# A change to a kernel

A Trainium2 kernel in raw Bass. Each change is traced through the code before it is run; then its result is given, and at the end why.

## The inputs

From the reference program:

~~~python
kernel_name = 'mk_flamingo_gated_d1_seqx_r2_3cc987'
~~~

The reference program's inputs, by name, type and shape:

~~~text
x: float32 [8, 512, 1024]
ctx_2048: float32 [8, 512, 1024]
g_xattn: float32 [1]
g_ffn: float32 [1]
L0_xattn_time_decay: float32 [1024]
L0_xattn_time_first: float32 [1024]
L0_ffn_w1: float32 [4096, 1024]
L0_ffn_b1: float32 [4096]
L0_ffn_w2: float32 [1024, 4096]
L0_ffn_b2: float32 [1024]
~~~

## The kernel

This version passes the check below. Parts that the changes do not touch are left out, as marked.

~~~python
import concourse.bass as bass
from concourse import mybir
from contextlib import ExitStack
F32 = mybir.dt.float32
BF16 = mybir.dt.bfloat16
ALU = mybir.AluOpType
ACT = mybir.ActivationFunctionType
AX = mybir.AxisListType.X
RMAX = bass.bass_isa.ReduceOp.max
class Chain:
    def __init__(self, eng, sem):
        self.eng, self.sem, self.base, self.n = eng, sem, 0, 0
# ... lines 13 to 29 left out
    def sync(self):
        self.eng.wait_ge(self.sem, self.base + self.n)
def ge(eng, sem, value):
    if not isinstance(value, int) or value > 0:
        eng.wait_ge(sem, value)
def flamingo_wkv_ffn(nc, x, ctx, g_xattn, g_ffn, time_decay, time_first, w1, b1, w2, b2, out):
    NB, T, D = x.shape
    I = w1.shape[0]
    P = 128
    NT = T // P
    NC = D // P
    NI = I // P
    HALF = D // 2
    CH = NC // 2
    NTB = NB
    G0 = 4
# ... lines 46 to 50 left out
    QMAX, QEPS, LNEPS = 127.0, 1e-8, 1e-5
# ... lines 52 to 56 left out
    def batch_view(t, b):
        return t[bass.ds(b, 1)].rearrange("o (t p) c -> p (o t) c", p=P)
    with ExitStack() as es:
        def sb(name, shape, dt):
            return es.enter_context(nc.sbuf_tensor(name, shape, dt))
        def sem(name):
            return es.enter_context(nc.semaphore(name))
# ... lines 64 to 66 left out
        def words(at, n):
            return arena[:, at:at + n]
        def x_at(b):
            return arena[:, bass.ds(A_W + b * XS, XS)].rearrange("p (t c) -> p t c", t=NT)
        V = [words(i * 2048, 2048).rearrange("p (t c) -> p t c", t=NT) for i in range(4)]
        EK = [words(8192 + i * 2048, 2048).rearrange("p (t c) -> p t c", t=NT) for i in range(2)]
        S_W = T + 2
        STATE = words(12288, 2 * S_W).rearrange("p (a s) -> p a s", a=2)
        ND = [words(13320 + i * 1024, 1024).rearrange("p (a s) -> p a s", a=2) for i in range(2)]
# ... lines 76 to 84 stand in the diff
        W1B = [words(X[4] + 2048 + i * 512, 512).bitcast(BF16) for i in range(2)]
        W1S = [words(a, 512).bitcast(BF16).rearrange("p (c i) -> p c i", c=NC)
               for a in (X[4] + 3072, X[4] + 3584, X[6], X[6] + 512)]
        W2F = words(X[5], I)
        HF = [words(X[4] + i * 2048, 2048) for i in range(4)]
        W2B = [words(X[6] + 1024 + i * 512, 512).bitcast(BF16) for i in range(2)]
        SROW = words(X[6] + 2048, D)
        BROW = words(X[6] + 3072, D)
# ... lines 93 to 97 left out
        w1T0 = sb("w1T0", [P, G0, NC, P], BF16)
        qb = sb("qb", [P, 2, D], BF16)
        identf = sb("identf", [P, P], F32)
        identb = sb("identb", [P, P], BF16)
        hmax = sb("hmax", [P, G0 * NTB + (NI - G0) * NG], F32)
# ... lines 103 to 110 stand in the diff
        cols = sb("cols", [P, 2 * NC + NI], F32)
        td, tf_, b1c = cols[:, 0:NC], cols[:, NC:2 * NC], cols[:, 2 * NC:2 * NC + NI]
        am1, sw1, iw1, sc1 = (sb(n, [P, 2 * G0], F32) for n in ("am1", "sw1", "iw1", "sc1"))
        am2, sw2 = (sb(n, [P, NC], F32) for n in ("am2", "sw2"))
        dec, eu, lsc, lbi = (sb(n, [P, NC], F32) for n in ("dec", "eu", "lsc", "lbi"))
        one = sb("one", [P, 24], F32)
        g2, tg = one[:, 0:2], one[:, 2:4]
        eps_c, magic_c = one[:, 4:5], one[:, 5:6]
        amr, ams, y0, y1, y2c, isx, sx = (one[:, i:i + 1] for i in range(6, 13))
        hmr, hms, sh, ish, tsh, iw2 = (one[:, i:i + 1] for i in range(13, 19))
        psum = es.enter_context(nc.psum_tensor("psum", [P, 8, 512], F32))
        def bank(k):
            return psum[:, k, :]
# ... lines 124 to 137 stand in the diff
        x2_st, x2_st7 = sem("x2_st"), sem("x2_st7")
        v2_ready, r2_ready, am_ready, amr_ready, ylog_ready, q_coef = (
            sem(n) for n in ("v2_ready", "r2_ready", "am_ready", "amr_ready", "ylog_ready", "q_coef"))
        xn_ready, qb_ready, xq_T, xq_ready = (sem(n) for n in ("xn_ready", "qb_ready", "xq_T", "xq_ready"))
        mm1, gelu, h_max = sem("mm1"), sem("gelu"), sem("h_max")
        h_st = [sem(f"h_st{i}") for i in range(4)]
        w1_ld = [sem(f"w1_ld{i}") for i in range(2)]
        w1_inv, w1_b, w1_T = sem("w1_inv"), sem("w1_b"), sem("w1_T")
        w2_ld = sem("w2_ld")
        w2_inv, w2_b, w2_T, w2_ready = (sem(n) for n in ("w2_inv", "w2_b", "w2_T", "w2_ready"))
        sw2_st, srow_ld, brow_ld = sem("sw2_st"), sem("srow_ld"), sem("brow_ld")
        hm_ready, hmr_ready, h_coef, srow_ok, brow_ok = (
            sem(n) for n in ("hm_ready", "hmr_ready", "h_coef", "srow_ok", "brow_ok"))
        hf_ld = [sem(f"hf_ld{i}") for i in range(4)]
        hn_ready, hq_ready, mm2 = (sem(n) for n in ("hn_ready", "hq_ready", "mm2"))
        x2b_ld = [sem(f"x2b_ld{i}") for i in range(2)]
        x2b_ok, o_ready = sem("x2b_ok"), sem("o_ready")
        o_st = [sem(f"o_st{i}") for i in range(2)]
        dve_own, act_own = sem("dve_own"), sem("act_own")
        act_stat, pool_own = sem("act_stat"), sem("pool_own")
        act_steps, pool_steps, dve_steps = sem("act_steps"), sem("pool_steps"), sem("dve_steps")
        RAMP_GELU = G0 * NTB
        LAST = NB - 1
        AHEAD = NT + 2
        with nc.Block() as block:
            @block.sync
            def _(sp):
                def load_x(b, par):
                    sp.dma_start(x_at(b), batch_view(x, b)).then_inc(x_ld[par], 16)
                    load_v(b, par)
                def load_v(b, par):
# ... lines 169 to 186 stand in the diff
                    sp.dma_start(batch_view(x2_dram, b), x_at(b)).then_inc(done, 16)
                def next_load(b, par):
                    sp.wait_ge(kv_T, NC * (b + 1))
                    load_x(b + 2, par)
                next_load(0, 0)
                with sp.Fori(0, 2) as it:
                    for k in range(2):
                        b = 2 * it + 1 + k
                        store_x2(b - 1, x2_st)
                        next_load(b, (1 + k) % 2)
# ... lines 197 to 202 stand in the diff
                    sp.wait_ge(gelu, G0 * (tb + 1))
                    for i in range(G0):
                        sp.dma_start(h_dram[bass.ds(2 * tb, 2), :, i, :].rearrange("t p s -> p t s"),
                                     h_ramp(tb)[:, i, :].rearrange("p (t s) -> p t s", t=2)
                                     ).then_inc(h_st[k], 16)
                for tb in range(NTB - 1):
                    store_ramp(tb, tb % 4)
                    if tb == 4:
                        for m in (4, 5):
                            sp.dma_start(W1F[m % 2], w1[m * P:(m + 1) * P, :]).then_inc(w1_ld[m % 2], 16)
# ... lines 213 to 296 left out
            def _(pool):
# ... lines 298 to 305 left out
                def round_weights(dst, src, inv, done):
                    own(nc.gpsimd.tensor_scalar(src, src, inv, MAGIC, ALU.mult, ALU.add))
                    pool.sem_inc(pool_steps, 1)
                    nc.gpsimd.tensor_scalar(dst, src, 1.0, -MAGIC, ALU.mult, ALU.add).then_inc(done, 1)
                def ekv(b, gen, par, hf, tiles):
                    pool.wait_ge(v_ld[2 * par + hf], 16 * gen)
                    for t in tiles:
                        pool.wait_ge(ek_ready, NC * b + NT * hf + t + 1)
                        v = V[2 * par + hf][:, t, :]
                        nc.gpsimd.tensor_tensor(v, v, EK[hf][:, t, :], ALU.mult).then_inc(ekv_ready, 1)
                def divide(n, s):
                    pool.wait_ge(recip, n + 1)
                    nd = ND[s % 2]
                    nc.gpsimd.tensor_tensor(nd[:, 0, :], nd[:, 0, :], nd[:, 1, :], ALU.mult).then_inc(y_ready, 1)
                def batch(b, gen, gen_next, par, last):
                    for s in range(NC):
                        if s < 2:
                            ekv(b, gen, par, 1, (2 * s, 2 * s + 1))
# ... lines 324 to 333 stand in the diff
                    batch(2 * it + 2, it + 2, it + 2, 0, False)
                batch(LAST, NB // 2, None, 1, True)
                pool.wait_ge(am_ready, 1)
                nc.gpsimd.partition_all_reduce(ams, amr, P, RMAX).then_inc(amr_ready, 1)
                def round_w1(m, slot, k):
                    pool.wait_ge(w1_inv, m + 1)
                    ge(pool, w1_T, m - 1)
                    pool.sem_inc(pool_steps, 1)
                    round_weights(W1B[slot], W1F[slot], iw1[:, G0 + k:G0 + k + 1], w1_b)
                def round_w2(u, r, slot, k):
                    pool.wait_ge(w2_inv, r + 1)
                    ge(pool, w2_T, u - 1)
                    pool.sem_inc(pool_steps, 1)
# ... lines 347 to 378 left out
            def _(act):
                own = Chain(act, act_own)
                stat = Lagged(act, act_stat)
                def apart():
                    act.sem_inc(act_steps, 1)
                def x_sums(b, gen, par, tiles):
                    act.wait_ge(x_ld[par], 16 * gen)
                    for t in tiles:
                        k = stat.slot()
                        apart()
                        stat.count(nc.scalar.activation(qb[:, k, :], x_at(b)[:, t, :], ACT.Identity, scale=-1.0 / D,
                                                        accum_out=nm[:, NT * par + t:NT * par + t + 1]))
                def x_squares(b, par, tiles):
                    for t in tiles:
                        c = NT * par + t
                        k = stat.slot()
                        apart()
                        stat.count(nc.scalar.activation(qb[:, k, :], x_at(b)[:, t, :], ACT.Square, bias=nm[:, c:c + 1],
# ... lines 397 to 403 stand in the diff
                def exp_k(b, par, hf, tiles):
                    act.wait_ge(x_coef, b + 1)
                    ge(act, kv_T, NC * (b - 1) + CH * (hf + 1))
                    apart()
                    for t in tiles:
                        c = NT * par + t
                        nc.scalar.activation(EK[hf][:, t, :], x_at(b)[:, t, hf * HALF:(hf + 1) * HALF], ACT.Exp,
                                             scale=rstd[:, c:c + 1], bias=kb[:, c:c + 1]).then_inc(ek_ready, 1)
                def x2_sums(b, tiles):
                    act.wait_ge(x2_ready, NC * (b + 1))
                    for t in tiles:
                        k = stat.slot()
                        apart()
                        stat.count(nc.scalar.activation(qb[:, k, :], x_at(b)[:, t, :], ACT.Identity, scale=-1.0 / D,
                                                        accum_out=nm2[:, bass.ds(NT * b + t, 1)]))
                def x2_square(b, t):
                    stat.sync()
                    if t:
                        act.wait_ge(x2_max, NT * b + t)
                    apart()
                    nc.scalar.activation(SQ, x_at(b)[:, t, :].rearrange("p (a s) -> p a s", a=2), ACT.Square,
                                         bias=nm2[:, bass.ds(NT * b + t, 1)],
                                         accum_out=ss2[:, bass.ds(NT * b + t, 1)]).then_inc(x2_sq, 1)
                def reciprocal(n, s):
                    den = ND[s % 2][:, 1, :]
                    act.wait_ge(nd_ready, n + 1)
                    own(nc.scalar.activation(den, den, ACT.Ln, scale=lsc[:, s:s + 1]))
                    nc.scalar.activation(den, den, ACT.Exp, scale=-1.0, bias=lbi[:, s:s + 1]).then_inc(recip, 1)
                def batch(b, gen_next, par, first, last):
                    for s in range(NC):
                        reciprocal(NC * b + s, s)
                        if s < 2:
                            exp_k(b, par, 1, (2 * s, 2 * s + 1))
                        if s == 0 and not last:
                            x_sums(b + 1, gen_next, 1 - par, ACT_TILES)
                        if s == 1 and not last:
                            x_squares(b + 1, 1 - par, ACT_TILES)
                        if s == 2 and not first:
                            x2_sums(b - 1, (0, 1, 2))
                        if s == 2 and not last:
                            x_rsqrt(b + 1, 1 - par)
                        if s == 3 and not first:
                            x2_sums(b - 1, (3,))
                        if s == 4 and not last:
# ... lines 448 to 458 stand in the diff
                own(nc.scalar.activation(dec[:, :], td[:, :], ACT.Exp))
                nc.scalar.activation(dec[:, :], dec[:, :], ACT.Exp, scale=-1.0).then_inc(const_ok, 1)
                nc.scalar.activation(eu[:, :], tf_[:, :], ACT.Exp).then_inc(const_ok, 1)
                own(nc.scalar.activation(lsc[:, :], lbi[:, :], ACT.Exp))
                exp_k(0, 0, 0, range(NT))
                batch(0, 1, 0, True, False)
# ... lines 465 to 478 stand in the diff
                act.wait_ge(amr_ready, 2)
                own(nc.scalar.activation(y0, ams, ACT.Ln))
# ... lines 481 to 485 left out
                def ramp_gelu(tb, i):
                    act.wait_ge(mm1, G0 * tb + i + 1)
                    apart()
                    nc.scalar.activation(h_ramp(tb)[:, i, :], bank(i), ACT.Gelu, scale=sc1[:, i:i + 1],
                                         bias=b1c[:, i:i + 1]).then_inc(gelu, 1)
                act.wait_ge(x2_st, 16 * 7)
                act.wait_ge(x2_st7, 16)
# ... lines 493 to 498 stand in the diff
                        normalise(NT * tb + i + AHEAD)
                for tb in (NTB - 2, NTB - 1):
# ... lines 501 to 504 left out
                def group_gelu(q, jj, tg):
# ... lines 506 to 508 left out
                    act.wait_ge(h_st[tg], 2 * 16 * G0 + 16 * (j - G0))
# ... lines 510 to 526 left out
            def _(dve):
# ... lines 528 to 542 left out
                def residual(b, n, s):
                    dve.wait_ge(y_T, n + 1)
                    xs = x_at(b)[:, :, s * P:(s + 1) * P]
                    nc.vector.scalar_tensor_tensor(out=xs, in0=bank(4 + s % 2).rearrange("p (t c) -> p t c", t=NT),
                                                   scalar=tg[:, 0:1], in1=xs, op0=ALU.mult, op1=ALU.add
                                                   ).then_inc(x2_ready, 1)
# ... lines 549 to 553 left out
                def x_coefs(b, par):
                    c = slice(NT * par, NT * par + NT)
                    dve.wait_ge(x_r0, b + 1)
                    own(nc.vector.tensor_scalar(rt[:, c], ss[:, c], 1.0 / D, LNEPS, ALU.mult, ALU.add))
# ... lines 558 to 580 stand in the diff
                                            ).then_inc(x2_max, 1)
                def batch(b, gen_next, par, first, last):
                    for s in range(NC):
                        n = NC * b + s
                        scan(n, s)
                        if s >= 2:
                            residual(b, n - 2, s - 2)
# ... lines 588 to 651 stand in the diff
                    tb_x = arena[:, bass.ds(A_W + k * D, D)]
# ... lines 653 to 664 stand in the diff
                    round_x(k + 2, 2)
# ... lines 666 to 682 stand in the diff
                round_x(3, 3)
# ... lines 684 to 701 stand in the diff
                    nc.vector.tensor_copy(W1S[slot], bank_t(6 + slot % 2)).then_inc(w1_ready, 1)
                def prep_w2(r):
                    dve.wait_ge(w2_ld, 16 * (r + 1))
                    c = bass.ds(r, 1)
                    own(nc.vector.tensor_reduce(am2[:, c], W2F, axis=AX, op=ALU.max, apply_absolute_value=True))
                    w_scales_last = w_scales(am2[:, c], sw2[:, c], iw2)
                    w_scales_last.then_inc(w2_inv, 1)
                W2_LINKS = 2
# ... lines 710 to 725 stand in the diff
                    nc.vector.tensor_reduce(hmax[:, bass.ds(RAMP_GELU + g, 1)], HST[tg_], axis=AX, op=ALU.max,
                                            apply_absolute_value=True).then_inc(h_max, 1)
                def turn_dve(q, jj, last):
# ... lines 729 to 746 left out
                with dve.Fori(1, NQ - 1) as q:
                    own.enter(G0 * W1_LINKS + W2_LINKS, q - 1)
# ... lines 749 to 754 stand in the diff
                nc.vector.tensor_reduce(hmr, hmax[:, :], axis=AX, op=ALU.max).then_inc(hm_ready, 1)
                dve.wait_ge(hmr_ready, 1)
# ... lines 757 to 764 stand in the diff
                        dve.wait_ge(mm2, 2 * (B - 1))
                    nc.vector.tensor_scalar(HQ[par][:, 8 * k:8 * k + 8, :],
                                            HF[k].rearrange("p (i s) -> p i s", i=8), -MAGIC, None, ALU.add
                                            ).then_inc(hq_ready, 1)
                def finish(B, tt):
                    dve.wait_ge(mm2, 2 * B + tt + 1)
                    own(nc.vector.tensor_tensor(T2B[tt].rearrange("p (a s) -> p a s", a=2),
                                                psum[:, 2 * tt:2 * tt + 2, :],
                                                SROW.rearrange("p (a s) -> p a s", a=2), ALU.mult))
                    dve.wait_ge(x2b_ok, 2 * B + tt + 1)
# ... lines 775 to 780 stand in the diff
                finish(0, 0)
                finish(0, 1)
                with dve.Fori(0, (NB2 - 2) // 2) as it:
                    own.enter(4, it)
# ... lines 785 to 794 left out
            def _(pe):
                def transposes(dst, src, n, ident):
                    for i in range(n):
# ... lines 798 to 809 stand in the diff
                        pe.wait_ge(ekv_ready, NC * b + NT * (hf + 1))
                    ge(pe, nd_ready, n - 1)
                    for a, src in enumerate((V[2 * par + hf], EK[hf])):
                        last = transposes(lambda t: bank(2 * (c % 2) + a)[:, t * P:(t + 1) * P],
                                          lambda t: src[:, t, cc * P:(cc + 1) * P], NT, identf[:, :])
                    last.then_inc(kv_T, 1)
# ... lines 816 to 820 left out
                def batch(b, par, first, last):
                    for s in range(NC):
                        if s < NC - 1:
                            kv_transpose(b, par, s + 1)
                        elif not last:
# ... lines 826 to 843 stand in the diff
                    pe.wait_ge(w1_ready, G0 + m - 1)
                    transposes(lambda c: bank_t(6 + slot)[:, c, :], lambda c: W1B[slot][:, c * P:(c + 1) * P], NC,
                               identb[:, :]).then_inc(w1_T, 1)
                def ramp_product(tb, i):
                    ge(pe, gelu, G0 * (tb - 1) + i + 1)
                    for c in range(NC):
                        last = nc.tensor.matmul(bank(i), w1T0[:, i, c, :], xqT(tb)[:, c, :],
                                                start=(c == 0), stop=(c == NC - 1))
                    last.then_inc(mm1, 1)
                def ramp(tb, more):
                    pe.wait_ge(xq_ready, NT * (tb + 1))
# ... lines 855 to 869 stand in the diff
                ramp(NTB - 1, False)
                def w2_transpose(u, slot):
                    pe.wait_ge(w2_b, u + 1)
                    ge(pe, w2_ready, u - 1)
                    transposes(lambda c: bank_t(4 + slot)[:, c, :], lambda c: W2B[slot][:, c * P:(c + 1) * P], NC,
                               identb[:, :]).then_inc(w2_T, 1)
                def group_product(q, jj, tg_):
                    j = G0 * q + jj
                    g = NG * (j - G0) + tg_
                    if tg_ == 0:
                        pe.wait_ge(w1_ready, j + 1)
                    pe.wait_ge(gelu, RAMP_GELU + g - 1)
                    for c in range(NC):
                        for h in range(2):
                            last = nc.tensor.matmul(bank(2 * (tg_ % 2) + h), W1S[jj][:, c, :],
# ... lines 885 to 903 left out
                def block_product(B, par):
                    for tt in range(2):
                        ge(pe, o_ready, 2 * (B - 1) + tt + 1)
                        for i in range(NI):
                            if tt == 0 and i % 8 == 0:
                                pe.wait_ge(hq_ready, 4 * B + i // 8 + 1)
                            for h in range(2):
                                last = nc.tensor.matmul(bank(2 * tt + h), HQ[par][:, i, tt * P:(tt + 1) * P],
# ... lines 912 to 938 left out
~~~

## The check

Each version is built for the chip and then run in the instruction-level simulator with its race detector on. The run must end, and the outputs must be finite and agree with the reference within bounds. A version can fail by a data race, a semaphore race, a deadlock, NaN or inf, wrong values, a read of memory that it has not written, or a refusal by the build. The simulator fills memory that was never written with NaN and refuses most reads of bytes that still belong to an earlier tile. The race detector takes semaphore waits and drains, with what follows from them, as order. Queue order serves between TensorE's matmuls and transposes, except in the row-tile case below; on another engine it does not order a compute instruction's write after an earlier compute instruction's read, whatever the distance. It also counts as data races, when nothing orders them, two engines on one PSUM bank and 32-partition quadrant, reads included; two matmuls from different row tiles of one tiling mode into one bank and quadrant; and two Pool instructions in which different Q7 cores both read or both write the same 16 partitions, the cores being counted from each operand's start partition. A wait on an engine's compute instruction covers its earlier compute instructions. Most reads of SBUF or PSUM bytes last written under another tensor's name are refused, padding included.

## Change 1, to the kernel above

~~~diff
--- before.py
+++ after.py
@@ -76,9 +76,9 @@
         def xqT(tb):
             return arena[:, bass.ds(tb * 2048, 2048)].bitcast(BF16).rearrange("p (c s) -> p c s", c=NC)
         HQ = [words(i * 4096, 4096).bitcast(BF16).rearrange("p (i s) -> p i s", i=NI) for i in range(2)]
+        W1F0 = [words(i * D, D) for i in range(G0)]
+        W1B0 = [words(8192 + i * 512, 512).bitcast(BF16) for i in range(G0)]
         X = [A_W + b * XS for b in range(NB)]
-        W1F0 = [words(X[7] + i * D, D) for i in range(G0)]
-        W1B0 = [words(X[6] + i * 512, 512).bitcast(BF16) for i in range(G0)]
         ROWS = words(X[6] + 2048, P)
         W2T = words(X[0], 4 * XS).bitcast(BF16).rearrange("p (i h) -> p i h", i=NI)
         W1F = [words(X[4] + i * D, D) for i in range(2)]
@@ -103,8 +103,8 @@
         nm, ss, lv, rstd, rt, kb = (sb(n, [P, 2 * NT], F32) for n in
                                         ("nm", "ss", "lv", "rstd", "rt", "kb"))
         DVE_TILES, ACT_TILES = range(NT // 2), range(NT // 2, NT)
-        bns = sb("bns", [P, len(DVE_TILES), 12], F32)
-        bnm = sb("bnm", [P, len(DVE_TILES), 2], F32)
+        bns = sb("bns", [P, NT, 12], F32)
+        bnm = sb("bnm", [P, NT, 2], F32)
         NTT = NB * NT
         nm2, ss2, mx2, rs2, tq2, qs, qo = (sb(n, [P, NTT], F32) for n in
                                            ("nm2", "ss2", "mx2", "rs2", "tq2", "qs", "qo"))
@@ -124,14 +124,18 @@
         def bank_t(k):
             return psum[:, k, :].bitcast(BF16).rearrange("p (c i) -> p c i", c=NC)
         SQ = psum[:, 6:8, :]
+        SQ_LAST = (SQ, psum[:, 4:6, :])
         ident_f, ident_ok = sem("ident_f"), sem("ident_ok")
         const_ld, rows_zero, rows_T, w1a_ld = sem("const_ld"), sem("rows_zero"), sem("rows_T"), sem("w1a_ld")
+        g_ld = sem("g_ld")
+        x0_ld = [sem(f"x0_ld{t}") for t in range(NT)]
         x_ld = [sem(f"x_ld{i}") for i in range(2)]
         v_ld = [sem(f"v_ld{i}") for i in range(4)]
-        memset_ok, const_dve, const_ok = sem("memset_ok"), sem("const_dve"), sem("const_ok")
+        tanh_ok, memset_ok, const_dve, const_ok = sem("tanh_ok"), sem("memset_ok"), sem("const_dve"), sem("const_ok")
         w1a_inv, w1a_b, w1a_t, w1_ready = sem("w1a_inv"), sem("w1a_b"), sem("w1a_t"), sem("w1_ready")
         bn_ready, x_r0, x_coef = sem("bn_ready"), sem("x_r0"), sem("x_coef")
-        ek_ready, ekv_ready = sem("ek_ready"), sem("ekv_ready")
+        ek_ready, ekv_ready, ekv_dve = sem("ek_ready"), sem("ekv_ready"), sem("ekv_dve")
+        bn2_ready = sem("bn2_ready")
         kv_T, scans, nd_ready, recip, y_ready, y_T, x2_ready = (
             sem(n) for n in ("kv_T", "scans", "nd_ready", "recip", "y_ready", "y_T", "x2_ready"))
         x2_sq, x2_max = sem("x2_sq"), sem("x2_max")
@@ -169,18 +173,19 @@
                     for hf in range(2):
                         sp.dma_start(V[2 * par + hf], batch_view(ctx, b)[:, :, hf * HALF:(hf + 1) * HALF]
                                      ).then_inc(v_ld[2 * par + hf], 16)
-                sp.dma_start(x_at(0), batch_view(x, 0)).then_inc(x_ld[0], 16)
-                for i in range(G0):
-                    sp.dma_start(W1F0[i], w1[i * P:(i + 1) * P, :]).then_inc(w1a_ld, 16)
-                load_v(0, 0)
+                def load_x0(t):
+                    sp.dma_start(x_at(0)[:, t, :], x[0, t * P:(t + 1) * P, :]).then_inc(x0_ld[t], 16)
+                load_x0(0)
+                for i, g in enumerate((g_xattn, g_ffn)):
+                    sp.dma_start(g2[:, i:i + 1], g.rearrange("(a n) -> a n", a=1).to_broadcast([P, 1])
+                                 ).then_inc(g_ld, 16)
+                for t in range(1, NT):
+                    load_x0(t)
                 sp.wait_ge(rows_zero, 1)
                 sp.dma_start(ROWS[0:NC, :], time_decay.rearrange("(c p) -> c p", p=P)).then_inc(const_ld, 16)
                 sp.dma_start(ROWS[NC:2 * NC, :], time_first.rearrange("(c p) -> c p", p=P)).then_inc(const_ld, 16)
                 sp.dma_start(ROWS[2 * NC:2 * NC + NI, :], b1.rearrange("(i p) -> i p", p=P)).then_inc(const_ld, 16)
-                sp.dma_start(g2[:, 0:1], g_xattn.rearrange("(a n) -> a n", a=1).to_broadcast([P, 1])
-                             ).then_inc(const_ld, 16)
-                sp.dma_start(g2[:, 1:2], g_ffn.rearrange("(a n) -> a n", a=1).to_broadcast([P, 1])
-                             ).then_inc(const_ld, 16)
+                load_v(0, 0)
                 load_x(1, 1)
                 def store_x2(b, done):
                     sp.wait_ge(x2_ready, NC * (b + 1))
@@ -197,6 +202,9 @@
                 store_x2(4, x2_st)
                 next_load(5, 1)
                 store_x2(5, x2_st)
+                sp.wait_ge(kv_T, NC * LAST)
+                for i in range(G0):
+                    sp.dma_start(W1F0[i], w1[i * P:(i + 1) * P, :]).then_inc(w1a_ld, 16)
                 store_x2(6, x2_st)
                 store_x2(7, x2_st7)
                 def store_ramp(tb, k):
@@ -324,10 +332,12 @@
                         if s in (5, 6) and not last:
                             ekv(b + 1, gen_next, 1 - par, 0, (2 * s - 10, 2 * s - 9))
                         divide(NC * b + s, s)
-                for i in range(G0):
-                    pool.wait_ge(w1a_inv, i + 1)
-                    round_weights(W1B0[i], W1F0[i], iw1[:, i:i + 1], w1a_b)
-                ekv(0, 1, 0, 0, range(NT))
+                        if last and s >= CH:
+                            i = s - CH
+                            pool.wait_ge(w1a_inv, i + 1)
+                            pool.wait_ge(kv_T, NC * LAST + CH)
+                            round_weights(W1B0[i], W1F0[i], iw1[:, i:i + 1], w1a_b)
+                ekv(0, 1, 0, 0, (0, 1))
                 batch(0, 1, 1, 0, False)
                 with pool.Fori(0, (NB - 2) // 2) as it:
                     batch(2 * it + 1, it + 1, it + 2, 1, False)
@@ -397,7 +407,8 @@
                                                         accum_out=ss[:, c:c + 1]))
                 def x_rsqrt(b, par):
                     c = slice(NT * par, NT * par + NT)
-                    stat.sync()
+                    if not isinstance(b, int) or b > 0:
+                        stat.sync()
                     act.wait_ge(bn_ready, b + 1)
                     own(nc.scalar.activation(lv[:, c], ss[:, c], ACT.Ln, scale=1.0 / D, bias=eps_c))
                     nc.scalar.activation(rstd[:, c], lv[:, c], ACT.Exp, scale=-0.5).then_inc(x_r0, 1)
@@ -448,11 +459,9 @@
                             exp_k(b + 1, 1 - par, 0, range(NT))
                         if s in (3, 4, 5, 6) and not first:
                             x2_square(b - 1, s - 3)
-                act.wait_ge(const_ld, 80)
-                own(nc.scalar.activation(tg, g2, ACT.Tanh))
+                act.wait_ge(g_ld, 32)
+                nc.scalar.activation(tg, g2, ACT.Tanh).then_inc(tanh_ok, 1)
                 nc.scalar.preload_act_table_set("natural_log_exp_and_others")
-                x_sums(0, 1, 0, ACT_TILES)
-                x_squares(0, 0, ACT_TILES)
                 act.wait_ge(memset_ok, 1)
                 x_rsqrt(0, 0)
                 act.wait_ge(const_dve, 1)
@@ -465,14 +474,22 @@
                 with act.Fori(0, (NB - 2) // 2) as it:
                     own.enter(2 * (NC + 1), it)
                     stat.enter(2 * (2 * len(ACT_TILES) + NT), it)
-                    batch(2 * it + 1, it + 2, 1, False, False)
+                    batch(2 * it + 1, it + 1, 1, False, False)
                     batch(2 * it + 2, it + 2, 0, False, False)
                 own.leave((NB - 2) // 2)
                 stat.leave((NB - 2) // 2)
                 batch(LAST, None, 1, False, True)
-                x2_sums(LAST, range(NT))
+                x2_sums(LAST, (0,))
+                stat.sync()
                 for t in range(NT):
-                    x2_square(LAST, t)
+                    c = NT * LAST + t
+                    if t == 1:
+                        act.wait_ge(bn2_ready, 1)
+                    if t >= 2:
+                        act.wait_ge(x2_max, c - 1)
+                    nc.scalar.activation(SQ_LAST[t % 2], x_at(LAST)[:, t, :].rearrange("p (a s) -> p a s", a=2),
+                                         ACT.Square, bias=nm2[:, c:c + 1], accum_out=ss2[:, c:c + 1]
+                                         ).then_inc(x2_sq, 1)
                 act.wait_ge(v2_ready, 1)
                 own(nc.scalar.activation(rs2[:, :], tq2[:, :], ACT.Ln))
                 nc.scalar.activation(rs2[:, :], rs2[:, :], ACT.Exp, scale=-0.5).then_inc(r2_ready, 1)
@@ -493,6 +510,7 @@
                 act.wait_ge(q_coef, 1)
                 for k in range(AHEAD):
                     normalise(k)
+                act.wait_ge(q_coef, 2)
                 with act.Fori(0, NTB - 2) as tb:
                     for i in range(G0):
                         ramp_gelu(tb, i)
@@ -558,23 +576,50 @@
                     newton(rstd[:, c], rt[:, c], lv[:, c])
                     own(nc.vector.tensor_tensor(kb[:, c], nm[:, c], rstd[:, c], ALU.mult))
                     nc.vector.tensor_scalar(kb[:, c], kb[:, c], -SHIFT, None, ALU.add).then_inc(x_coef, 1)
-                def x_bn(b, gen, par):
-                    dve.wait_ge(x_ld[par], 16 * gen)
-                    for i, t in enumerate(DVE_TILES):
-                        for a in range(2):
-                            last_bn = nc.vector.bn_stats(bns[:, i, 6 * a:6 * a + 6],
-                                                         x_at(b)[:, t, a * HALF:(a + 1) * HALF])
-                            if a:
-                                own(last_bn)
+                def bn_half(b, t, a):
+                    return nc.vector.bn_stats(bns[:, t, 6 * a:6 * a + 6], x_at(b)[:, t, a * HALF:(a + 1) * HALF])
+                def bn_join(tiles):
                     dve.sem_inc(dve_steps, 1)
-                    for i, t in enumerate(DVE_TILES):
-                        last_bn = nc.vector.bn_aggr(bnm[:, i, :], bns[:, i, :])
-                        if i:
-                            own(last_bn)
-                    c = slice(NT * par, NT * par + len(DVE_TILES))
-                    own(nc.vector.tensor_scalar(nm[:, c], bnm[:, :, 0], -1.0, None, ALU.mult))
-                    nc.vector.tensor_scalar(ss[:, c], bnm[:, :, 1], float(D), None, ALU.mult).then_inc(bn_ready, 1)
-                X_LINKS = 6 + 4
+                    for t in tiles:
+                        last_bn = nc.vector.bn_aggr(bnm[:, t, :], bns[:, t, :])
+                    own(last_bn)
+                def x_bn(b, gen, par, tiles):
+                    if gen is not None:
+                        dve.wait_ge(x_ld[par], 16 * gen)
+                    for t in tiles:
+                        if gen is None:
+                            dve.wait_ge(x0_ld[t], 16)
+                        bn_half(b, t, 0)
+                        last_bn = bn_half(b, t, 1)
+                    own(last_bn)
+                    bn_join(tiles)
+                    c = slice(NT * par, NT * par + len(tiles))
+                    own(nc.vector.tensor_scalar(nm[:, c], bnm[:, 0:len(tiles), 0], -1.0, None, ALU.mult))
+                    nc.vector.tensor_scalar(ss[:, c], bnm[:, 0:len(tiles), 1], float(D), None, ALU.mult
+                                            ).then_inc(bn_ready, 1)
+                X_LINKS = 6 + 3
+                X2_BN = range(1, NT)
+                def x2_bn(a):
+                    dve.wait_ge(x2_ready, NC * LAST + CH * (a + 1))
+                    for t in X2_BN:
+                        last_bn = bn_half(LAST, t, a)
+                    if a:
+                        own(last_bn)
+                        bn_join(X2_BN)
+                        nc.vector.tensor_scalar(nm2[:, NT * LAST + 1:NTT], bnm[:, 1:NT, 0], -1.0, None, ALU.mult
+                                                ).then_inc(bn2_ready, 1)
+                def w_scales(am, sw, inv):
+                    own(nc.vector.tensor_scalar(sw, am, 1.0 / QMAX, QEPS, ALU.mult, ALU.max))
+                    dve.sem_inc(dve_steps, 1)
+                    return nc.vector.reciprocal(inv, sw)
+                def prep_w1a(i):
+                    dve.wait_ge(w1a_ld, 16 * G0)
+                    own(nc.vector.tensor_reduce(am1[:, i:i + 1], W1F0[i], axis=AX, op=ALU.max,
+                                                apply_absolute_value=True))
+                    w_scales(am1[:, i:i + 1], sw1[:, i:i + 1], iw1[:, i:i + 1]).then_inc(w1a_inv, 1)
+                def evict_w1a(i):
+                    dve.wait_ge(w1a_t, i + 1)
+                    nc.vector.tensor_copy(w1T0[:, i], bank_t(i)).then_inc(w1_ready, 1)
                 def x2_largest(b, t):
                     dve.wait_ge(x2_sq, NT * b + t + 1)
                     nc.vector.tensor_reduce(mx2[:, bass.ds(NT * b + t, 1)], SQ, axis=mybir.AxisListType.XY, op=ALU.max
@@ -588,64 +633,67 @@
                         elif not first:
                             residual(b - 1, n - 2, s + NC - 2)
                         if s == 0 and not last:
-                            x_bn(b + 1, gen_next, 1 - par)
+                            x_bn(b + 1, gen_next, 1 - par, DVE_TILES)
                         if s == 3 and not last:
                             x_coefs(b + 1, 1 - par)
+                        if last and 1 <= s <= G0:
+                            prep_w1a(s - 1)
                         if s >= 4 and not first:
                             x2_largest(b - 1, s - 4)
+                        if last and s == CH + 2:
+                            x2_bn(0)
                 own(nc.vector.memset(eps_c, LNEPS))
                 own(nc.vector.memset(STATE[:, :, :], 0.0))
                 nc.vector.memset(magic_c, MAGIC).then_inc(memset_ok, 1)
-                def w_scales(am, sw, inv):
-                    own(nc.vector.tensor_scalar(sw, am, 1.0 / QMAX, QEPS, ALU.mult, ALU.max))
-                    dve.sem_inc(dve_steps, 1)
-                    return nc.vector.reciprocal(inv, sw)
-                x_bn(0, 1, 0)
-                dve.wait_ge(w1a_ld, 16 * G0)
-                for i in range(G0):
-                    own(nc.vector.tensor_reduce(am1[:, i:i + 1], W1F0[i], axis=AX, op=ALU.max,
-                                                apply_absolute_value=True))
-                    w_scales(am1[:, i:i + 1], sw1[:, i:i + 1], iw1[:, i:i + 1]).then_inc(w1a_inv, 1)
-                    if i == 1:
-                        x_coefs(0, 0)
+                x_bn(0, None, 0, range(NT))
                 dve.wait_ge(rows_T, 1)
                 own(nc.vector.tensor_copy(cols[:, :], bank(3)[:, 0:2 * NC + NI]))
                 own(nc.vector.tensor_scalar(lbi[:, :], tf_[:, :], 0.0, -1.0, ALU.max, ALU.mult))
                 own(nc.vector.tensor_scalar(lbi[:, :], lbi[:, :], -UCAP, SHIFT, ALU.max, ALU.add))
                 nc.vector.tensor_scalar(tf_[:, :], tf_[:, :], UCAP, None, ALU.min).then_inc(const_dve, 1)
-                for i in range(G0):
-                    dve.wait_ge(w1a_t, i + 1)
-                    nc.vector.tensor_copy(w1T0[:, i], bank_t(4 + i)).then_inc(w1_ready, 1)
+                x_coefs(0, 0)
+                dve.wait_ge(v_ld[0], 16)
+                for t in (2, 3):
+                    dve.wait_ge(ek_ready, t + 1)
+                    nc.vector.tensor_tensor(V[0][:, t, :], V[0][:, t, :], EK[0][:, t, :], ALU.mult
+                                            ).then_inc(ekv_dve, 1)
                 dve.wait_ge(const_ok, 2)
+                dve.wait_ge(tanh_ok, 1)
                 batch(0, 1, 0, True, False)
                 with dve.Fori(0, (NB - 2) // 2) as it:
                     own.enter(2 * X_LINKS, it)
-                    batch(2 * it + 1, it + 2, 1, False, False)
+                    batch(2 * it + 1, it + 1, 1, False, False)
                     batch(2 * it + 2, it + 2, 0, False, False)
                 own.leave((NB - 2) // 2)
                 batch(LAST, None, 1, False, True)
                 N = NC * NB
                 residual(LAST, N - 2, NC - 2)
                 residual(LAST, N - 1, NC - 1)
+                x2_bn(1)
                 for t in range(NT):
-                    x2_largest(LAST, t)
+                    dve.wait_ge(x2_sq, NT * LAST + t + 1)
+                    nc.vector.tensor_reduce(mx2[:, NT * LAST + t:NT * LAST + t + 1], SQ_LAST[t % 2],
+                                            axis=mybir.AxisListType.XY, op=ALU.max).then_inc(x2_max, 1)
                 nc.vector.tensor_scalar(tq2[:, :], ss2[:, :], 1.0 / D, LNEPS, ALU.mult, ALU.add).then_inc(v2_ready, 1)
+                dve.wait_ge(v2_ready, 1)
+                dve.wait_ge(x2_max, NTT)
+                own(nc.vector.reciprocal(qo[:, :], tq2[:, :]))
+                own(nc.vector.tensor_tensor(qo[:, :], qo[:, :], mx2[:, :], ALU.mult))
+                nc.vector.tensor_reduce(amr, qo[:, :], axis=AX, op=ALU.max).then_inc(am_ready, 1)
+                evict_w1a(0)
+                dve.wait_ge(amr_ready, 1)
+                nc.vector.tensor_scalar(ams, ams, (QMAX * QEPS) ** 2, None, ALU.max).then_inc(amr_ready, 1)
                 dve.wait_ge(r2_ready, 1)
                 newton(rs2[:, :], tq2[:, :], qs[:, :])
-                own(nc.vector.tensor_tensor(qo[:, :], rs2[:, :], rs2[:, :], ALU.mult))
-                dve.wait_ge(x2_max, NTT)
-                own(nc.vector.tensor_tensor(qo[:, :], qo[:, :], mx2[:, :], ALU.mult))
-                nc.vector.tensor_reduce(amr, qo[:, :], axis=AX, op=ALU.max).then_inc(am_ready, 1)
-                dve.wait_ge(amr_ready, 1)
-                nc.vector.tensor_scalar(ams, ams, (QMAX * QEPS) ** 2, None, ALU.max).then_inc(amr_ready, 1)
                 dve.wait_ge(ylog_ready, 1)
                 newton(y0, ams, y1)
                 own(nc.vector.tensor_scalar(isx, y0, QMAX, None, ALU.mult))
+                own(nc.vector.tensor_scalar(qs[:, :], rs2[:, :], isx, None, ALU.mult))
+                nc.vector.tensor_tensor(qo[:, :], nm2[:, :], qs[:, :], ALU.mult).then_inc(q_coef, 1)
                 own(nc.vector.tensor_tensor(y2c, y0, ams, ALU.mult))
                 own(nc.vector.tensor_scalar(sx, y2c, 1.0 / QMAX, None, ALU.mult))
-                own(nc.vector.tensor_scalar(qs[:, :], rs2[:, :], isx, None, ALU.mult))
-                own(nc.vector.tensor_scalar(sc1[:, 0:G0], sw1[:, 0:G0], sx, None, ALU.mult))
-                nc.vector.tensor_tensor(qo[:, :], nm2[:, :], qs[:, :], ALU.mult).then_inc(q_coef, 1)
+                nc.vector.tensor_scalar(sc1[:, 0:G0], sw1[:, 0:G0], sx, None, ALU.mult).then_inc(q_coef, 1)
+                evict_w1a(1)
                 def round_x(k, t):
                     dve.wait_ge(xn_ready, k + 1)
                     ge(dve, xq_T, k - 1)
@@ -653,12 +701,19 @@
                     nc.vector.tensor_scalar(qb[:, t % 2, :], tb_x, MAGIC, -MAGIC, ALU.add, ALU.add).then_inc(qb_ready, 1)
                 def evict_x(tb, t):
                     dve.wait_ge(xq_T, NT * tb + t + 1)
-                    nc.vector.tensor_copy(xqT(tb)[:, :, t * P:(t + 1) * P], bank_t(4 + t % 2)).then_inc(xq_ready, 1)
+                    nc.vector.tensor_copy(xqT(tb)[:, :, t * P:(t + 1) * P], bank_t(4 + t)).then_inc(xq_ready, 1)
                 def ramp_max(tb, i):
                     c = G0 * tb + i
                     dve.wait_ge(gelu, c + 1)
                     nc.vector.tensor_reduce(hmax[:, bass.ds(c, 1)], h_ramp(tb)[:, i, :], axis=AX, op=ALU.max,
                                             apply_absolute_value=True).then_inc(h_max, 1)
+                def prep_w1(m, slot, k, gen):
+                    col = G0 + k
+                    dve.wait_ge(w1_ld[slot], 16 * gen)
+                    own(nc.vector.tensor_reduce(am1[:, col:col + 1], W1F[slot], axis=AX, op=ALU.max,
+                                                apply_absolute_value=True))
+                    own(w_scales(am1[:, col:col + 1], sw1[:, col:col + 1], iw1[:, col:col + 1]))
+                    nc.vector.tensor_scalar(sc1[:, col:col + 1], sw1[:, col:col + 1], sx, None, ALU.mult).then_inc(w1_inv, 1)
                 def ramp(tb, more):
                     k = NT * (tb + 1)
                     evict_x(tb + 1, 0)
@@ -666,17 +721,21 @@
                     evict_x(tb + 1, 1)
                     round_x(k + 3, 3)
                     ramp_max(tb, 0)
-                    ramp_max(tb, 1)
                     evict_x(tb + 1, 2)
                     if more:
                         round_x(k + 4, 0)
+                    ramp_max(tb, 1)
                     evict_x(tb + 1, 3)
                     if more:
                         round_x(k + 5, 1)
+                    else:
+                        prep_w1(0, 0, 0, 1)
+                        prep_w1(1, 1, 1, 1)
                     ramp_max(tb, 2)
                     ramp_max(tb, 3)
                 round_x(0, 0)
                 round_x(1, 1)
+                evict_w1a(2)
                 evict_x(0, 0)
                 round_x(2, 2)
                 evict_x(0, 1)
@@ -684,18 +743,12 @@
                 evict_x(0, 2)
                 round_x(4, 0)
                 evict_x(0, 3)
+                evict_w1a(3)
                 round_x(5, 1)
                 with dve.Fori(0, NTB - 2) as tb:
                     ramp(tb, True)
                 dve.wait_ge(h_st[0], 2 * 16 * G0)
                 ramp(NTB - 2, False)
-                def prep_w1(m, slot, k, gen):
-                    col = G0 + k
-                    dve.wait_ge(w1_ld[slot], 16 * gen)
-                    own(nc.vector.tensor_reduce(am1[:, col:col + 1], W1F[slot], axis=AX, op=ALU.max,
-                                                apply_absolute_value=True))
-                    own(w_scales(am1[:, col:col + 1], sw1[:, col:col + 1], iw1[:, col:col + 1]))
-                    nc.vector.tensor_scalar(sc1[:, col:col + 1], sw1[:, col:col + 1], sx, None, ALU.mult).then_inc(w1_inv, 1)
                 W1_LINKS = 3
                 def evict_w1(m, slot):
                     dve.wait_ge(w1_T, m + 1)
@@ -710,16 +763,12 @@
                 def evict_w2(u, r, k):
                     dve.wait_ge(w2_T, u + 1)
                     nc.vector.tensor_copy(W2T[:, 8 * k:8 * k + 8, bass.ds(r * P, P)], bank_t(4 + k % 2)).then_inc(w2_ready, 1)
-                prep_w1(0, 0, 0, 1)
-                prep_w1(1, 1, 1, 1)
                 ramp_max(NTB - 1, 0)
                 evict_w1(0, 0)
                 ramp_max(NTB - 1, 1)
                 evict_w1(1, 1)
                 ramp_max(NTB - 1, 2)
                 ramp_max(NTB - 1, 3)
-                dve.wait_ge(brow_ld, 16)
-                nc.vector.tensor_scalar(BROW, BROW, tg[:, 1:2], None, ALU.mult).then_inc(brow_ok, 1)
                 def group_max(q, jj, tg_):
                     g = NG * (G0 * (q - 1) + jj) + tg_
                     dve.wait_ge(gelu, RAMP_GELU + g + 1)
@@ -749,6 +798,8 @@
                     for jj in range(G0):
                         turn_dve(q, jj, False)
                 own.leave(NQ - 2)
+                dve.wait_ge(brow_ld, 16)
+                nc.vector.tensor_scalar(BROW, BROW, tg[:, 1:2], None, ALU.mult).then_inc(brow_ok, 1)
                 for jj in range(G0):
                     turn_dve(NQ - 1, jj, True)
                 dve.wait_ge(h_max, RAMP_GELU + NG * (NI - G0))
@@ -757,8 +808,6 @@
                 own(nc.vector.tensor_scalar(sh, hms, 1.0 / QMAX, QEPS, ALU.mult, ALU.max))
                 nc.vector.reciprocal(ish, sh).then_inc(h_coef, 1)
                 own(nc.vector.tensor_tensor(tsh, sh, tg[:, 1:2], ALU.mult))
-                dve.wait_ge(srow_ld, 16)
-                nc.vector.tensor_scalar(SROW, SROW, tsh, None, ALU.mult).then_inc(srow_ok, 1)
                 def round_h(B, k, par):
                     dve.wait_ge(hn_ready, 4 * B + k + 1)
                     if not isinstance(B, int) or B >= 2:
@@ -775,6 +824,8 @@
                     nc.vector.tensor_tensor(X2B[tt], X2B[tt], T2B[tt], ALU.add).then_inc(o_ready, 1)
                 for k in range(4):
                     round_h(0, k, 0)
+                dve.wait_ge(srow_ld, 16)
+                nc.vector.tensor_scalar(SROW, SROW, tsh, None, ALU.mult).then_inc(srow_ok, 1)
                 for k in range(4):
                     round_h(1, k, 1)
                 dve.wait_ge(srow_ok, 1)
@@ -798,12 +849,8 @@
                         last = nc.tensor.transpose(dst(i), src(i), ident)
                     return last
                 pe.wait_ge(ident_ok, 1)
-                pe.wait_ge(const_ld, 80)
+                pe.wait_ge(const_ld, 48)
                 transposes(lambda i: bank(3)[:, 0:P], lambda i: ROWS, 1, identf[:, :]).then_inc(rows_T, 1)
-                for i in range(G0):
-                    pe.wait_ge(w1a_b, i + 1)
-                    transposes(lambda c: bank_t(4 + i)[:, c, :], lambda c: W1B0[i][:, c * P:(c + 1) * P], NC,
-                               identb[:, :]).then_inc(w1a_t, 1)
                 def kv_transpose(b, par, c):
                     n, hf, cc = NC * b + c, c // CH, c % CH
                     if cc == 0:
@@ -826,18 +873,23 @@
                             kv_transpose(b + 1, 1 - par, 0)
                         if not (first and s == 0):
                             y_transpose(NC * b + s - 1, s - 1)
+                pe.wait_ge(ekv_dve, 2)
                 kv_transpose(0, 0, 0)
-                pe.wait_ge(w1_ready, G0)
                 batch(0, 0, True, False)
                 with pe.Fori(0, (NB - 2) // 2) as it:
                     batch(2 * it + 1, 1, False, False)
                     batch(2 * it + 2, 0, False, False)
                 batch(LAST, 1, False, True)
                 y_transpose(NC * NB - 1, 1)
+                pe.wait_ge(nd_ready, NC * NB)
+                for i in range(G0):
+                    pe.wait_ge(w1a_b, i + 1)
+                    transposes(lambda c: bank_t(i)[:, c, :], lambda c: W1B0[i][:, c * P:(c + 1) * P], NC,
+                               identb[:, :]).then_inc(w1a_t, 1)
                 def xq_transpose(k, t):
                     pe.wait_ge(qb_ready, k + 1)
-                    ge(pe, xq_ready, k - 1)
-                    transposes(lambda c: bank_t(4 + t % 2)[:, c, :], lambda c: qb[:, t % 2, c * P:(c + 1) * P], NC,
+                    ge(pe, xq_ready, k - 3)
+                    transposes(lambda c: bank_t(4 + t)[:, c, :], lambda c: qb[:, t % 2, c * P:(c + 1) * P], NC,
                                identb[:, :]).then_inc(xq_T, 1)
                 def w1_transpose(m, slot):
                     pe.wait_ge(w1_b, m + 1)
@@ -855,15 +907,14 @@
                     for i in range(G0):
                         ramp_product(tb, i)
                         if more:
-                            if i < 3:
-                                xq_transpose(NT * (tb + 1) + i, i)
-                            if i == 2:
-                                xq_transpose(NT * (tb + 1) + 3, 3)
+                            for t in ((0, 1), (2,), (3,), ())[i]:
+                                xq_transpose(NT * (tb + 1) + t, t)
                         elif i in (1, 2):
                             w1_transpose(i - 1, i - 1)
-                pe.wait_ge(x2_ready, NC * NB)
+                pe.wait_ge(x2_max, NTT)
                 for t in range(NT):
                     xq_transpose(t, t)
+                pe.wait_ge(w1_ready, G0)
                 ramp(0, True)
                 with pe.Fori(1, NTB - 1) as tb:
                     ramp(tb, True)
~~~

### Trace

1. Hunks in order.
- W1F0 moves to words 0..4095 (the V[0], V[1] area), and W1B0 to 8192..10239 (the EK[0] area).
- bns and bnm grow to NT tiles.
- SQ_LAST adds banks 4,5. New semaphores are g_ld, x0_ld, tanh_ok, ekv_dve and bn2_ready.
- SP: x of batch 0 goes per tile on x0_ld, the gates on g_ld, and const_ld gets 48. The w1 loads move behind kv_T.
- Pool: the w1 rounding moves into the last batch. The first ekv covers tiles (0, 1) only.
- ACT: no x sums for batch 0, an earlier tanh, new x_ld generations, and a new last x2 section plus a second q_coef wait.
- DVE: x_bn is split, batch 0 uses four tiles, tiles 2 and 3 of V[0] are multiplied with ekv_dve increments, the w1 preparation and evictions move, and so do BROW and SROW.
- PE: const_ld 48, a wait on ekv_dve 2, the w1 transposes move to banks 0..3 at the end, and the xq transposes use banks 4..7.

2. Shapes. The layout of V (2048 words for four tiles of HALF) gives HALF = 512, D = 1024, NC = 8, NT = 4, CH = 4. S_W = T + 2 and the STATE/ND addresses give 1032 - 4 = 1028 = 2·(T+2), so T = 512 and NT = 4 agree. store_x2 up to 7 gives NB = 8.

3. x_ld generations. Does every wait match its load? x_ld[0] no longer gets the batch 0 load, so x2 gives it 16. batch(2*it+1, it+1, ...) waits 16 at it = 0 for batch 2, 32 for batch 4 and 48 for batch 6. x_ld[1] gets x1 and then x3, and batch(2*it+2, it+2) waits 32 at it = 0. batch(0, 1, ...) waits 16 for x1. ACT and DVE use the same numbers, and Pool's v_ld counts are not touched because load_v(0, 0) remains. These agree.

4. Start constants. const_ld receives three loads, 48, and PE waits 48. g_ld receives two, 32, and ACT waits 32. tg is first read by DVE's residual, after `dve.wait_ge(tanh_ok, 1)`. bank(3) is written by the rows transpose and read by DVE's copy into cols. PE's next writer of bank 3 is kv_transpose(0, 0, 1). The removed `pe.wait_ge(w1_ready, G0)` used to cover that. The new `pe.wait_ge(ekv_dve, 2)` stands on DVE instructions issued after the copy, and a wait covers the earlier ones of that engine, so the order holds.

5. DVE's part at the start. x_bn(0, None, 0, range(NT)) waits x0_ld[t] 16 for each tile. It then makes three own links outside the loop; in the loop x_bn also makes three, last_bn, bn_join and nm, which fits X_LINKS = 6 + 3. ACT's x_rsqrt(0, 0) waits bn_ready 1, which x_bn gives. x_coefs(0, 0) gives x_coef 1. exp_k(0, 0, 0, range(NT)) waits x_coef 1 and then raises ek_ready to 4. DVE waits v_ld[0] 16 and ek_ready 3 and 4, multiplies tiles 2 and 3, and raises ekv_dve to 2. Pool multiplies tiles 0 and 1. The tiles are disjoint, so the shared V[0] gives no overlap.

6. Who raises ekv_ready now, and does PE's wait fit? Pool's ekv does `.then_inc(ekv_ready, 1)` once per tile. Before, the call over range(NT) gave 4. Now `ekv(0, 1, 0, 0, (0, 1))` gives 2. The DVE pair raises another semaphore: `).then_inc(ekv_dve, 1)`. In kv_transpose the line under `if cc == 0:` is outside every hunk: `pe.wait_ge(ekv_ready, NC * b + NT * (hf + 1))`. For b = 0, c = 0 it gives hf = 0 and cc = 0, so it needs 0 + 4·1 = 4. After its ekv_dve wait PE stops at ekv_ready 4 with the value at 2.

7. Can Pool bring two more before that? Its next work is batch(0, 1, 1, 0, False), s = 0: `ekv(b, gen, par, 1, (0, 1))`, two tiles, which would give exactly 4. Tile 0 waits `ek_ready, NC * b + NT * hf + t + 1` = 0 + 4 + 0 + 1 = 5. ek_ready stands at 4 after the first exp_k.

8. Who raises ek_ready to 5? Only ACT's exp_k(0, 0, 1, (0, 1)), called in batch(0) at s = 0 after `reciprocal(NC * b + s, s)`. reciprocal(0, 0) does `act.wait_ge(nd_ready, 1)`. nd_ready comes out of the scan of step 0. The body of scan is left out, but it consumes the transposed banks that kv_T announces, and kv_T 1 is raised by `last.then_inc(kv_T, 1)` in kv_transpose(0, 0, 0), which is blocked. ACT's printed prologue has no other exp_k for hf = 1. No other printed line increments ekv_ready.

9. The cycle is therefore: PE waits ekv_ready 4 (Pool); Pool waits ek_ready 5 (ACT); ACT waits nd_ready 1 (DVE scan); DVE waits kv_T 1 (PE). Timing cannot help, since each count is fixed. Even apart from this, batch 1 would ask for 8 + 4 = 12 while Pool would have made 2 + 4 + 4 = 10.

10. Remaining places, briefly.
- W1F0 over V[0], V[1] is loaded after kv_T NC*LAST = 56, when batch 6's transposes are all done; batch 7 uses V[2], V[3].
- W1B0 over EK[0] is written after kv_T 60, when the first half of batch 7 has been read.
- The w1 transposes into banks 0..3 follow nd_ready 64.
- SQ_LAST[1] on banks 4,5 is first written at t = 1 behind bn2_ready, which follows the last residual reads of those banks.
- xq transposes into banks 4..7 wait x2_max NTT.
- q_coef 2 is waited before the gelu loop that reads sc1.

None of these is reached.

11. Weighing. The operands before the stop are legal and ordered as far as the printed lines show. The count mismatch on ekv_ready holds on every schedule and comes at the very first kv transpose. The forecast is a deadlock in batch 0, with PE, Pool, ACT and DVE waiting in a ring.

Verdict before the run: it deadlocks (chance of passing: 4 in 100).

### Result

The version deadlocked.

~~~text
DeadlockException: Deadlock detected!
simulate(): machine quiescent with 53 timeline(s) still parked — deadlock:
  core 0 I-1122: parked on SemWait { wait: SyncWait { sync_type: semaphore, id: 134, ant_name: Some("nd_ready"), wait_mode: sem_ge_imm, wait_value: Some(1), wait_reg: None }, receive_overhead_ns: 8 }
  core 0 I-2271: parked on SemWait { wait: SyncWait { sync_type: semaphore, id: 132, ant_name: Some("kv_T"), wait_mode: sem_ge_imm, wait_value: Some(1), wait_reg: None }, receive_overhead_ns: 7 }
[cut]
~~~

## Trying a fix

Step 6 found it: the message's kv_T wait for 1 is the DVE scan and its nd_ready wait for 1 is ACT's, both behind PE; the rest is cut. Pool's ekv_ready stays two short in every batch, so kv_transpose must ask for two less.

~~~diff
--- before.py
+++ after.py
@@ -855,5 +855,5 @@
                     n, hf, cc = NC * b + c, c // CH, c % CH
                     if cc == 0:
-                        pe.wait_ge(ekv_ready, NC * b + NT * (hf + 1))
+                        pe.wait_ge(ekv_ready, NC * b + NT * (hf + 1) - 2)
                     ge(pe, nd_ready, n - 1)
                     for a, src in enumerate((V[2 * par + hf], EK[hf])):
~~~

The first wait becomes 2, Pool's count for tiles 0 and 1; `pe.wait_ge(ekv_dve, 2)` already covers tiles 2 and 3. The second half asks for 6 = 2 + 4 and batch 1 for 10, exactly what Pool has made, so no wait is loosened. The generations, banks and w1 areas recount correctly. The remaining risk is a left-out line that also counts ekv_ready, or a later fault that the early stop hid. Chance of passing: 88 in 100.

The patched version passed the check.

The run confirms that the two-short wait was the whole fault under the check; a chip did not run the patched version. It cures the fault: `pe.wait_ge(ekv_dve, 2)` still guards DVE's tiles, and no overlap or part of the change is given up. Letting DVE raise `ekv_ready` itself is another place, not run. Giving the `kv_T` wait to the scan was a guess at left-out lines.

## Why change 1 failed

The rule comes from the code: a wait needs as many increments as it names, and every increment moved to another semaphore leaves the old running total short for good. Before the change, `ekv(0, 1, 0, 0, range(NT))` made all four and so protected the first wait and every later one. A chip would hang too (not run), since the page Debugging Trainium Hangs of the Trainium skill lists unsatisfiable semaphore waits as a cause of hangs.

The trace in hindsight. The forecast of a deadlock was right. Step 6 decided it, and steps 7 to 9 closed the ring; their numbers hold on recounting. The subtraction of 4 in step 2 has no ground in the printed code: the addresses give 1032 words, and `STATE` takes 1028 of them only if T is already 512. The values T = 512 and NT = 4 are right, since `residual` views a bank of 512 words as NT tiles of P columns. Step 8 leaned on the left-out body of the scan: the parked waits fit its reading, though the message names no engine. The batch 1 shortfall in step 9 is the same fault, and the one subtraction mends both. The closures of step 10 were not reached in the failing run; the patched version keeps those lines and passed.

To carry over. When part of a counted job moves to another engine with its own semaphore, recompute each wait on the old semaphore, for the first batch and for all later ones, because the total stays short by the moved increments.
